# A change to a kernel

A Trainium2 kernel in raw Bass. Each change is traced through the code before it is run; then its result is given, and at the end why.

## The inputs

The reference program's inputs, by name, type and shape:

~~~text
L0_attn_x: float32 [4, 1024, 256]
L0_attn_qkv_w: float32 [256, 768]
L0_attn_qkv_b: float32 [768]
L0_attn_gate_w: float32 [256, 256]
L0_attn_gate_b: float32 [256]
L0_attn_ln_g: float32 [256]
L0_attn_ln_b: float32 [256]
L0_ffn_w_q: float32 [256, 512]
L0_ffn_w_k: float32 [256, 512]
L0_ffn_w_gate: float32 [256, 64]
L0_ffn_value_experts: float32 [8, 8, 256, 64]
L0_ffn_output_experts: float32 [8, 8, 64, 256]
L1_attn_Wq: float32 [256, 256]
L1_attn_bq: float32 [256]
L1_attn_Wk: float32 [256, 256]
L1_attn_bk: float32 [256]
L1_attn_Wv: float32 [256, 256]
L1_attn_bv: float32 [256]
L1_attn_Wo: float32 [256, 256]
L1_attn_bo: float32 [256]
L1_attn_dp_w1: float32 [256, 128]
L1_attn_dp_b1: float32 [128]
L1_attn_ln_g: float32 [128]
L1_attn_ln_b: float32 [128]
L1_attn_dp_w2: float32 [128, 1]
L1_attn_dp_b2: float32 [1]
L1_attn_g_w1: float32 [1, 16]
L1_attn_g_b1: float32 [16]
L1_attn_g_w2: float32 [16, 1]
L1_attn_g_b2: float32 [1]
L1_ffn_w1_w: float32 [1024, 256]
L1_ffn_w1_s: float32 [1024]
L1_ffn_w2_w: float32 [1024, 256]
L1_ffn_w2_s: float32 [1024]
L1_ffn_h1_w: float32 [1024, 1024]
L1_ffn_h1_s: float32 [1024]
L1_ffn_h2_w: float32 [1024, 1024]
L1_ffn_h2_s: float32 [1024]
L1_ffn_w3_w: float32 [256, 1024]
L1_ffn_w3_s: float32 [256]
~~~

## The kernel

This version passes the check below. Parts that the changes do not touch are left out, as marked.

~~~python
from collections import namedtuple
from contextlib import ExitStack
import numpy as np
import concourse.bass as bass
from concourse import mybir
ALU = mybir.AluOpType
ACT = mybir.ActivationFunctionType
F32 = mybir.dt.float32
F32R = mybir.dt.float32r
BF16 = mybir.dt.bfloat16
AX_X = mybir.AxisListType.X
P = 128
D = 256
KC = D // P
SEQS = 4
T = 1024
NT = T // P
HALF = 512
NH = T // HALF
# ... lines 20 to 31 left out
        def sb(name, shape, dt=F32):
            return ctx.enter_context(nc.sbuf_tensor("sb_" + name, shape, dt))
        self.ps = ctx.enter_context(nc.psum_tensor("sums", [P, 8 * HALF], F32))
# ... lines 35 to 43 left out
def bank(ps, n, lo=0, hi=HALF, rows=slice(0, P)):
    return ps[rows, n * HALF + lo:n * HALF + hi]
# ... lines 46 to 49 left out
        self.engine, self.sem, self.n = engine, sem, 0
# ... lines 51 to 61 left out
def inverse_sd(step, dve, m, r, var, sd):
    step(dve.reciprocal(r, sd))
    step(dve.tensor_tensor(sd, r, r, ALU.mult))
    step(dve.scalar_tensor_tensor(sd, var, m.eps[:, 0:1], sd, ALU.add, ALU.mult))
    step(dve.tensor_scalar(sd, sd, -0.5, 1.5, ALU.mult, ALU.add))
# ... lines 67 to 72 left out
        last = dve.bn_stats(m.stats[:, t, :], m.nx[:, t, :])
# ... lines 74 to 76 left out
        last = dve.bn_aggr(m.moments[:, t, :], m.stats[:, t, :])
# ... lines 78 to 112 left out
def copy_weights(sp, m):
    at = 0
    for given in m.weights_given:
        _p, c, n = given.shape
        sp.dma_start(m.weights_copy[:, at:at + c * n], given.rearrange("p c n -> p (c n)")).then_inc(m.weights_copied, 16)
        at += c * n
# ... lines 119 to 145 left out
PROJ1 = "x_in transposed xT_ready gate_mm qk_mm v_mm gate_read half_gate k_gated min_ready relu_ready exp_ready v_read qkT_ready chain"
ATTN1 = "score_mm score_copied masked out_mm den y_ready y_out rden" + FETCH
def layer1(nc, ctx, m, I, src, dst):
    sb = lambda name, shape, dt=F32: ctx.enter_context(nc.sbuf_tensor("l1_" + name, shape, dt))
# ... lines 150 to 175 left out
    with nc.Fori(0, SEQS) as b:
        with nc.Block() as block:
            s = s1
            @block.gpsimd
            def _(pool):
                clear(pool, s2)
                for j in range(2 * NG):
                    n, c = divmod(j // 2, KC)
                    pool.wait_ge(s.exp_ready, j + 1)
                    out = (kT if j % 2 == 0 else qT)[:, c, n * HALF:(n + 1) * HALF]
                    pool.wait_ge(s.relu_ready, j + 1)
                    pool.tensor_tensor(out, out, neg[:, j, :], ALU.add).then_inc(s.qkT_ready, 1)
# ... lines 188 to 217 left out
            def _(act):
                entry_copy(act, m, s, xT, affine=(lng, lnb))
                for g in range(NG):
# ... lines 221 to 224 left out
                    for j in (2 * g, 2 * g + 1):
                        act.wait_ge(s.min_ready, j + 1)
                        act.activation(neg[:, j, :], neg[:, j, :], ACT.Exp).then_inc(s.exp_ready, 1)
            @block.vector
            def _(dve):
                for g in range(NG):
                    n, c = divmod(g, KC)
                    cols = slice(n * HALF, (n + 1) * HALF)
                    dve.wait_ge(s.gate_read, g + 1)
                    dve.tensor_scalar(gate[:, g, :], gate[:, g, :], 0.5, 0.5, ALU.mult, ALU.add).then_inc(s.half_gate, 1)
                    dve.wait_ge(s.half_gate, g + 1)
                    dve.wait_ge(s.qk_mm, 2 * g + 1)
                    dve.scalar_tensor_tensor(kg[:, g, :], bank(m.ps, 4 + g % 2), bqkv[:, 2 + c:3 + c], gate[:, g, :],
                                             ALU.add, ALU.mult).then_inc(s.k_gated, 1)
                    dve.wait_ge(s.k_gated, g + 1)
                    dve.tensor_scalar(neg[:, 2 * g, :], kg[:, g, :], 0.0, None, ALU.min).then_inc(s.min_ready, 1)
                    dve.tensor_scalar(kT[:, c, cols], kg[:, g, :], 0.0, None, ALU.max).then_inc(s.relu_ready, 1)
                    dve.wait_ge(s.qk_mm, 2 * g + 2)
                    q = bank(m.ps, 6 + g % 2)
                    dve.tensor_scalar(neg[:, 2 * g + 1, :], q, bqkv[:, c:c + 1], 0.0, ALU.add, ALU.min).then_inc(s.min_ready, 1)
                    dve.tensor_scalar(qT[:, c, cols], q, bqkv[:, c:c + 1], 0.0, ALU.add, ALU.max).then_inc(s.relu_ready, 1)
                for t in range(NT):
                    dve.wait_ge(s.v_mm, t + 1)
                    dve.tensor_tensor(v[:, t, 0:D], bank(m.ps, t % 2, 0, D), bv[:, :], ALU.add).then_inc(s.v_read, 1)
        with nc.Block() as block:
# ... lines 250 to 259 left out
            def _(pe):
                for k in range(NT + 1):
                    if k < NT:
# ... lines 263 to 268 left out
                        last.then_inc(s.score_mm, 1)
# ... lines 270 to 279 left out
            def _(act):
                for k in range(NT):
                    if k == 4:
                        fetch_sd(act, m, s)
                    act.wait_ge(s.score_mm, k + 1)
                    act.copy(AT[:, k, k * P:T], bank(m.ps, 2 * (k % 2), k * P, T)).then_inc(s.score_copied, 1)
            @block.vector
            def _(dve):
                fetch_stats(dve, m, s)
                for t in range(NT):
# ... lines 290 to 292 left out
                    dve.tensor_scalar(den[:, t, 0:1], bank(m.ps, 4 + t % 2, D, D + 1), DEN_EPS, None, ALU.add).then_inc(s.den, 1)
# ... lines 294 to 296 left out
                    dve.scalar_tensor_tensor(y[:, t, :], bank(m.ps, 4 + t % 2, 0, D), den[:, t, 1:2], m.x[:, t, :],
                                             ALU.mult, ALU.add).then_inc(s.y_ready, 1)
# ... lines 299 to 305 left out
ATTN2 = ("qk_mm qk_hi qk_parts max_mm max_read shift_ready score_mm exp_ready pv_mm o_read den_read "
# ... lines 307 to 310 left out
def layer2(nc, ctx, m, I, src, dst):
    sb = lambda name, shape, dt=F32: ctx.enter_context(nc.sbuf_tensor("l2_" + name, shape, dt))
# ... lines 313 to 323 left out
    half = lambda odd: slice(DH0 * odd, DH0 * odd + DH0)
    vcol = lambda h: half(h % 2)
    den_row = lambda h: slice(DH0 * (1 - h % 2), DH0 * (1 - h % 2) + 1)
# ... lines 327 to 346 left out
    def gates_and_values(own):
        sb = lambda name, shape, dt=F32: own.enter_context(nc.sbuf_tensor("l2a_" + name, shape, dt))
# ... lines 349 to 352 left out
        VM = 6
# ... lines 354 to 360 left out
        with nc.Block() as block:
# ... lines 362 to 367 left out
            def _(pe):
# ... lines 369 to 375 left out
                for n, (h, t) in enumerate(order):
# ... lines 377 to 401 left out
            def _(dve):
                step = Chain(dve, s.chain)
                for t in range(NT):
                    cols = slice(t * P, (t + 1) * P)
                    dve.wait_ge(s.xT_ready, t + 1)
                    dve.tensor_copy(xhi[:, :, cols], xT[:, :, cols]).then_inc(s.x_hi, 1)
                    dve.wait_ge(s.x_hi, t + 1)
                    dve.tensor_tensor(xlo[:, :, cols], xT[:, :, cols], xhi[:, :, cols].bitcast(F32), ALU.subtract).then_inc(s.x_parts, 1)
# ... lines 410 to 412 left out
                step(dve.tensor_scalar(z[:, :], e[:, :], 1.0, None, ALU.add))
                step(dve.reciprocal(g[:, :], z[:, :]))
                step(dve.tensor_reduce(top[:, :], by_head(g), AX_X, ALU.max))
# ... lines 416 to 418 left out
                step(dve.tensor_reduce(win[:, :], by_head(first), AX_X, ALU.max))
# ... lines 420 to 422 left out
                for n, (h, t) in enumerate(order):
# ... lines 424 to 427 left out
                    at = (t * H0 + h) * NE
                    dve.tensor_tensor(vm[:, n % VM, :].rearrange("p (e k) -> p e k", e=NE),
                                      bank(m.ps, n % RING).rearrange("p (e k) -> p e k", e=NE),
                                      gm[:, at:at + NE].unsqueeze(2).to_broadcast([P, NE, DH0]), ALU.mult).then_inc(s.value_masked, 1)
                    if not pooled(n):
                        dve.wait_ge(s.value_masked, n + 1)
                        dve.tensor_reduce(vx[:, t, h, vcol(h)], vm[:, n % VM, :].rearrange("p (e k) -> p k e", e=NE),
                                          AX_X, ALU.add).then_inc(s.v_ready, 1)
            @block.gpsimd
            def _(pool):
# ... lines 438 to 446 left out
                for n, (h, t) in enumerate(order):
                    if t == 1 and 1 <= h < H0 - 1:
                        expert_lo(h + 1)
                    if pooled(n):
                        pool.wait_ge(s.value_masked, n + 1)
                        slot = vm[:, n % VM, :]
                        step(pool.tensor_tensor(slot[:, 0:256], slot[:, 0:256], slot[:, 256:512], ALU.add))
                        step(pool.tensor_tensor(slot[:, 0:128], slot[:, 0:128], slot[:, 128:256], ALU.add))
                        pool.tensor_tensor(vx[:, t, h, vcol(h)], slot[:, 0:64], slot[:, 64:128], ALU.add).then_inc(s.pool_v_ready, 1)
    def attention(own, b):
        sb = lambda name, shape, dt=F32: own.enter_context(nc.sbuf_tensor("l2b_" + name, shape, dt))
        RK = 4
        kst, qst, qlo = (sb(n, [P, RK, T], F32R) for n in ("kst", "qst", "qlo"))
# ... lines 460 to 466 left out
        through = lambda k: sum(kk <= k for kk, _lo, _hi in units)
        parts = [(kind, n) for kind in "kq" for n in range(NH)]
        part_at = {0: 0, 1: 1, 2: 2, 4: 3}
        MAX, PV, PROJ = 3, 5, 7
        def proj_bank(c, j):
            return PROJ if c else (PROJ, 0, 1, 2)[j]
        def max_bank(h, k):
            if h == 0:
                return PV if k % 2 else MAX
            return MAX + (k % 2 if k >= NT // 2 else 0)
        with nc.Block() as block:
# ... lines 478 to 488 left out
            def _(pe):
# ... lines 490 to 498 left out
                def maxima(h, k):
# ... lines 500 to 502 left out
                    if h and k <= NT // 2:
                        pe.wait_ge(s.max_read, NT * h + k)
                    elif k >= 2:
                        pe.wait_ge(s.max_read, NT * h + k - 1)
                    for lo, hi in halves(0, (t + 1) * P):
                        pe.matmul(bank(m.ps, max_bank(h, k), lo, hi), qst[:, h % RK, t * P:(t + 1) * P], kst[:, h % RK, lo:hi],
                                  start=True, stop=True)
                    pe.matmul(bank(m.ps, max_bank(h, k), t * P, (t + 1) * P), m.ident16[:, :], m.mask_qk[:, :],
                              start=False, stop=True, skip_group_check=True).then_inc(s.max_mm, 1)
                def scores(h, k):
                    for n, (kk, lo, hi) in enumerate(units, U * h):
# ... lines 514 to 517 left out
                        if n >= 3:
                            pe.wait_ge(s.exp_ready, n - 2)
                        out, keys = bank(m.ps, n % 3, 0, hi - lo), kst[:, h % RK, k * P:(k + 1) * P]
                        pe.matmul(out, keys, qst[:, h % RK, lo:hi], start=True, stop=False)
# ... lines 522 to 524 left out
                        pe.matmul(out, m.negones[:, :], shift[:, h % 2, lo:hi], start=False, stop=True).then_inc(s.score_mm, 1)
                def weighted(h, k):
                    pe.wait_ge(s.exp_ready, U * h + through(k))
                    if k == 0 and h:
                        pe.wait_ge(s.o_read, h)
# ... lines 530 to 533 left out
                    last.then_inc(s.pv_mm, 1)
# ... lines 535 to 550 left out
            def _(act):
                def exps(h, k):
                    for n, (kk, lo, hi) in enumerate(units, U * h):
                        if kk != k:
                            continue
                        act.wait_ge(s.score_mm, n + 1)
                        if NT * h + k >= 2:
                            act.wait_ge(s.pv_mm, NT * h + k - 1)
                        act.activation(prob[:, k % 2, lo:hi], bank(m.ps, n % 3, 0, hi - lo), ACT.Exp,
                                       scale=SCALE0).then_inc(s.exp_ready, 1)
                def hi_parts(c, j):
                    kind, n = parts[j]
                    cols = slice(n * HALF, (n + 1) * HALF)
                    act.wait_ge(s.qk_mm, 4 * c + j + 1)
                    if c >= 2:
                        act.wait_ge(s.score_mm, U * (2 * c - 2))
                    for odd in (0, 1):
                        got, slot = bank(m.ps, proj_bank(c, j), 0, HALF, half(odd)), (2 * c + odd) % RK
                        if kind == "k":
                            last = act.copy(kst[half(odd), slot, cols], got)
                        else:
                            for to in (0, 1):
                                last = act.copy(qst[half(to), slot, cols], got)
                    last.then_inc(s.qk_hi, 1)
                def den_out(h):
                    act.wait_ge(s.pv_mm, NT * (h + 1))
# ... lines 577 to 592 left out
            def _(dve):
                def lo_parts(c, j):
                    kind, n = parts[j]
                    cols = slice(n * HALF, (n + 1) * HALF)
                    dve.wait_ge(s.qk_hi, 4 * c + j + 1)
                    for odd in (0, 1):
                        got, slot = bank(m.ps, proj_bank(c, j), 0, HALF, half(odd)), (2 * c + odd) % RK
                        if kind == "k":
                            last = dve.tensor_tensor(kst[half(1 - odd), slot, cols], got, kst[half(odd), slot, cols].bitcast(F32),
                                                     ALU.subtract)
                        else:
                            for to in (0, 1):
                                last = dve.tensor_tensor(qlo[half(to), slot, cols], got, qst[half(odd), slot, cols].bitcast(F32),
                                                         ALU.subtract)
                    last.then_inc(s.qk_parts, 1)
                def head_out(h):
                    dve.wait_ge(s.pv_mm, NT * (h + 1))
                    dve.tensor_copy(oT[vcol(h), h // 2, :], bank(m.ps, PV, 0, T, vcol(h))).then_inc(s.o_read, 1)
                for step in range(H0 + 2):
                    h1, h2 = step - 1, step - 2
                    for k in range(NT):
                        if k == 0 and h2 >= 1:
                            head_out(h2 - 1)
                        if 0 <= h1 < H0:
                            t = NT - 1 - k
                            dve.wait_ge(s.max_mm, NT * h1 + k + 1)
                            dve.reduce_max(mx[:, h1, t:t + 1], bank(m.ps, max_bank(h1, k), 0, (t + 1) * P), AX_X).then_inc(s.max_read, 1)
# ... lines 620 to 625 left out
            def _(pool):
                clear(pool, s1)
                for h in range(H0):
                    if h >= 2:
                        pool.wait_ge(s.score_mm, U * (h - 1))
                    for k in range(NT):
                        t = NT - 1 - k
                        pool.wait_ge(s.max_read, NT * h + k + 1)
                        pool.tensor_scalar(shift[:, h % 2, t * P:(t + 1) * P], m.ident[:, :], mx[:, h, t:t + 1], None,
                                           ALU.mult).then_inc(s.shift_ready, 1)
    def output_experts(own, b):
        sb = lambda name, shape, dt=F32: own.enter_context(nc.sbuf_tensor("l2c_" + name, shape, dt))
# ... lines 638 to 641 left out
        RT, AHEAD = 4, 3
# ... lines 643 to 656 left out
        with nc.Block() as block:
# ... lines 658 to 689 left out
            def _(act):
                def expert_hi(c, j):
                    es = slice(j * EH, (j + 1) * EH)
# ... lines 693 to 718 left out
            def _(dve):
                step = Chain(dve, s.chain)
                def expert_lo(c, j):
                    es = slice(j * EH, (j + 1) * EH)
# ... lines 723 to 731 left out
                tiles = lambda x: x.rearrange("p (t n) -> p t n", t=NT)
                dve.tensor_copy(hilo[:, :, 0, :], tiles(gn_hi[:, :].bitcast(F32)))
                dve.tensor_tensor(hilo[:, :, 1, :], tiles(gn[:, :]), tiles(gn_hi[:, :].bitcast(F32)),
                                  ALU.subtract).then_inc(s.hilo_ready, 1)
                for i, (c, e, n) in enumerate(blocks):
# ... lines 737 to 748 left out
                        dve.wait_ge(weight_in[j % 2], 16 * (j // 2 + 1))
                        dve.tensor_tensor(word[:, j % 2, :], word[:, j % 2, :], rounded[:, j % 2, :].bitcast(F32),
                                          ALU.not_equal).then_inc(s.weight_compared, 1)
                    if i - 2 in check_at:
                        j = check_at[i - 2]
                        dve.wait_ge(s.weight_compared, j + 1)
                        dve.reduce_max(worst[:, j:j + 1], word[:, j % 2, :], AX_X).then_inc(s.weight_checked, 1)
                dve.wait_ge(s.weight_checked, CHECKS)
                dve.reduce_max(worst[:, CHECKS:], worst[:, 0:CHECKS], AX_X).then_inc(s.worst, 1)
                dve.wait_ge(s.worst, 1)
                dve.tensor_tensor(m.misfit[:, :], m.misfit[:, :], worst[:, CHECKS:], ALU.max).then_inc(s.worst, 1)
                dve.wait_ge(s.out_mm, len(blocks))
                for t in range(NT):
                    dve.tensor_tensor(m.x[:, t, :], m.x[:, t, :], m.ps[:, t * D:(t + 1) * D], ALU.add).then_inc(s.y_ready, 1)
            @block.tensor
            def _(pe):
                for t in range(NT):
                    last = pe.transpose(bank(m.ps, 4, t * H0, (t + 1) * H0), dens[:, t * P:(t + 1) * P], m.ident[0:H0, 0:H0])
                last.then_inc(s.dens_turned, 1)
                pe.wait_ge(s.hilo_ready, 1)
                for t in range(NT):
                    last = pe.transpose(bank(m.ps, 5, t * P, (t + 1) * P), hilo[:, t, :, :].rearrange("p a b -> p (a b)"),
                                        m.ident[:, :])
                    if t % 4 == 3:
                        last.then_inc(s.gmT_mm, 1)
                for i in range(len(blocks) + AHEAD):
                    if i < len(blocks):
                        c, e, n = blocks[i]
                        pe.wait_ge(s.gmT_ready, NH)
                        if i >= 4:
                            pe.wait_ge(s.routed, i - 3)
                        pe.matmul(bank(m.ps, 4 + i % 4), sel[:, c * NE + e, :], gmT[:, n * HALF:(n + 1) * HALF],
                                  start=True, stop=True).then_inc(s.mask_mm, 1)
                    if i >= AHEAD:
                        k = i - AHEAD
                        c, e, n = blocks[k]
                        pe.wait_ge(s.oe_lo, 2 * c + e // EH + 1)
                        pe.wait_ge(s.routed_lo, k + 1)
                        for j in range(HALF // P):
                            t, cols = n * (HALF // P) + j, slice(j * P, (j + 1) * P)
                            for r, w in ((rhi, ohi), (rhi, olo), (rlo, ohi)):
                                last = pe.matmul(m.ps[:, t * D:(t + 1) * D], r[:, k % RT, cols], w[:, c % 2, e, :],
                                                 start=(c == e == 0 and t % 2 == 0 and r is rhi and w is ohi),
                                                 stop=(c == H0 // 2 - 1 and e == NE - 1 and r is rlo), skip_group_check=True)
                        last.then_inc(s.out_mm, 1)
    with nc.Fori(0, SEQS) as b:
        with ExitStack() as own:
            gates_and_values(own)
        with ExitStack() as own:
            attention(own, b)
        with ExitStack() as own:
            output_experts(own, b)
# ... lines 801 to 807 stand in the diff
    GROUPS = H1 // G1
    R = 4 * DH1
    HPC = P // R
    QC = H1 // HPC
    HF = 128
    GF = 16
    wq, wk, wv, wo = sb("wq", [P, KC, D]), sb("wk", [P, KC, D]), sb("wv", [P, KC, D]), sb("wo", [P, KC, D])
    bq, bk, bv, bo = sb("bq", [P, KC]), sb("bk", [P, KC]), sb("bv", [P, D]), sb("bo", [P, D])
    w1 = sb("w1", [P, KC, HF])
    hv = sb("hv", [P, 4, HF])
    gv = sb("gv", [P, 3, GF])
    b2 = sb("b2", [P, 2])
    select = sb("select", [P, 2, 2, 4, P], F32R)
    identr = sb("identr", [P, P], F32R)
    krow = sb("krow", [P, 1])
    rowpick = sb("rowpick", [P, 2, P], BF16)
    rowmask_qk, rowmask_kq = sb("rowmask_qk", [P, 2, P], BF16), sb("rowmask_kq", [P, 2, P], BF16)
    qst, kst = sb("qst", [P, QC, T], F32R), sb("kst", [P, QC, T], F32R)
    vx = sb("vx", [P, NT, H1, 2 * DH1])
    ld = signals(nc, ctx, "l3_load", "weights ones select")
    s0 = signals(nc, ctx, "l3_first", FETCH)
    s1 = signals(nc, ctx, "l3_proj", PROJ3)
    s2 = signals(nc, ctx, "l3_attn", ATTN3)
    s3 = signals(nc, ctx, "l3_out", OUT3)
    sf = signals(nc, ctx, "l3_next", FETCH)
    with ExitStack() as own:
        given = own.enter_context(nc.sbuf_tensor("l3_select_given", [P, 2 * 2 * 4 * P], F32))
        given_pick = own.enter_context(nc.sbuf_tensor("l3_pick_given", [P, 2, P], F32))
        given_mask = own.enter_context(nc.sbuf_tensor("l3_mask_given", [P, 2, 2, P], F32))
        def load(sp):
            pairs = [(wq, "wq3"), (wk, "wk3"), (wv, "wv3"), (wo, "wo3"), (bq, "bq3"), (bk, "bk3"), (bv, "bv3"), (bo, "bo3"),
                     (w1, "w13"), (hv, "hv3"), (gv, "gv3"), (b2, "b23"), (krow, "krow3"), (given_pick, "rowpick3"),
                     (given_mask, "rowmask3")]
            for tile, name in pairs:
                sp.dma_start(tile[:], I[name]).then_inc(ld.weights, 16)
            sp.dma_start(given[:, :], I["select3"]).then_inc(ld.weights, 16)
            sp.wait_ge(ld.weights, 16 * (len(pairs) + 1))
        def prepare(dve):
            dve.memset(vx[:, :, :, :], 1.0).then_inc(ld.ones, 1)
            dve.wait_ge(ld.weights, 16 * 16)
            dve.tensor_copy(select[:, :, :, :, :].rearrange("p a b r n -> p (a b r n)"),
                            given[:, :]).then_inc(ld.select, 1)
            dve.tensor_copy(rowpick[:, :, :], given_pick[:, :, :]).then_inc(ld.select, 1)
            dve.tensor_copy(rowmask_qk[:, :, :], given_mask[:, 0, :, :]).then_inc(ld.select, 1)
            dve.tensor_copy(rowmask_kq[:, :, :], given_mask[:, 1, :, :]).then_inc(ld.select, 1)
            dve.tensor_copy(identr[:, :], m.ident[:, :]).then_inc(ld.select, 1)
        fetch_first(nc, m, s0, src[0], load, prepare)
    def projections(own):
        sb = lambda name, shape, dt=F32: own.enter_context(nc.sbuf_tensor("l3a_" + name, shape, dt))
        xT = sb("xT", [P, KC, T])
        RZ = 4
        z, zhi, zlo = sb("z", [P, RZ, HALF]), sb("zhi", [P, RZ, HALF], F32R), sb("zlo", [P, RZ, HALF], F32R)
# ... lines 860 to 864 left out
        items = [(c, n, kind) for c in range(KC) for n in range(NH) for kind in (0, 1)]
# ... lines 866 to 869 left out
        PROJ, HIDDEN, VALUE, WARM = 6, 4, 4, 8
        GELU_AFTER, G_GELU_AFTER, TANH_AFTER = 1, 2, 3
        def spread(j):
            c, n, kind = items[j // 2]
            at, first = 2 * (j % 2), 4 * c + 2 * (j % 2)
            return (m.ps[:, at * HALF:(at + 2) * HALF].rearrange("p (a n) -> p a n", a=2),
                    (kst if kind else qst)[:, first:first + 2, n * HALF:(n + 1) * HALF])
        s = s1
        with nc.Block() as block:
            @block.tensor
            def _(pe):
# ... lines 881 to 887 left out
                def project(i):
                    c, n, kind = items[i]
# ... lines 890 to 897 left out
                for i, (c, n, kind) in enumerate(items):
                    if i + 2 < len(items):
# ... lines 900 to 920 left out
                for _ in range(WARM):
                    pe.matmul(bank(m.ps, PROJ), select[:, 0, 0, 0, :], select[:, 0, 0, :, :], start=True, stop=True)
            @block.scalar
            def _(act):
# ... lines 925 to 927 left out
                def split(i):
                    c, n, kind = items[i]
# ... lines 930 to 938 left out
                for i in range(len(items)):
                    if i + 2 < len(items):
                        split(i + 2)
                    for j in (2 * i, 2 * i + 1):
                        if not by_vector(j):
                            act.wait_ge(s.stack_mm, j + 1)
                            got, to = spread(j)
                            if items[i][2]:
# ... lines 947 to 959 left out
            def _(pool):
# ... lines 961 to 963 left out
                for i in range(len(items)):
# ... lines 965 to 968 left out
            def _(dve):
                step = Chain(dve, s.chain)
                over_t = lambda row, w: row.unsqueeze(1).to_broadcast([P, NT, w])
                over_f = lambda col, w: col.unsqueeze(2).to_broadcast([P, NT, w])
                def stack(i):
                    j = 2 * i + 1
                    dve.wait_ge(s.stack_mm, j + 1)
                    got, to = spread(j)
                    if items[i][2]:
                        dve.tensor_scalar(to, got, krow[:, 0:1], None, ALU.add).then_inc(s.dve_stacked, 1)
                    else:
                        dve.tensor_copy(to, got).then_inc(s.dve_stacked, 1)
                def value(t):
                    dve.wait_ge(s.v_mm, t + 1)
                    dve.tensor_tensor(v[:, t, :], bank(m.ps, VALUE + t % 2, 0, D), bv[:, :], ALU.add).then_inc(s.v_read, 1)
                def gated(t):
                    dve.wait_ge(s.v_read, t + 1)
                    dve.tensor_scalar(vx[:, t, :, 0:DH1], v[:, t, :].rearrange("p (h k) -> p h k", h=H1), gate[:, t:t + 1],
                                      None, ALU.mult).then_inc(s.vx_ready, 1)
                dve.wait_ge(s.h_mm, NT)
                step(dve.tensor_tensor(h[:, :, :], bank(m.ps, HIDDEN, 0, NT * HF).rearrange("p (t f) -> p t f", t=NT),
                                       over_t(hv[:, 0, :], HF), ALU.add))
                for t in range(NT):
                    last = dve.bn_stats(st[:, t, :], h[:, t, :])
                step(last)
                for t in range(NT):
                    dve.bn_aggr(mom[:, t, :], st[:, t, :]).then_inc(s.var_ready, 1)
                dve.wait_ge(s.sd_ready, 1)
                inverse_sd(step, dve, m, r[:, :], mom[:, :, 1], sd[:, :])
                step(dve.tensor_tensor(h[:, :, :], h[:, :, :], over_f(mom[:, :, 0], HF), ALU.subtract))
                step(dve.tensor_tensor(h[:, :, :], h[:, :, :], over_f(r[:, :], HF), ALU.mult))
                step(dve.tensor_tensor(h[:, :, :], h[:, :, :], over_t(hv[:, 1, :], HF), ALU.mult))
                dve.tensor_tensor(h[:, :, :], h[:, :, :], over_t(hv[:, 2, :], HF), ALU.add).then_inc(s.hn_ready, 1)
                value(0)
                value(1)
                dve.wait_ge(s.gelu_ready, 1)
                step(dve.tensor_tensor(h[:, :, :], h[:, :, :], over_t(hv[:, 3, :], HF), ALU.mult))
                step(dve.tensor_reduce(drift[:, :], h[:, :, :], AX_X, ALU.add))
                step(dve.tensor_scalar(drift[:, :], drift[:, :], b2[:, 0:1], None, ALU.add))
                step(dve.tensor_tensor(g[:, :, :], over_f(drift[:, :], GF), over_t(gv[:, 0, :], GF), ALU.mult))
                dve.tensor_tensor(g[:, :, :], g[:, :, :], over_t(gv[:, 1, :], GF), ALU.add).then_inc(s.g_ready, 1)
                value(2)
                dve.wait_ge(s.g_gelu, 1)
                step(dve.tensor_tensor(g[:, :, :], g[:, :, :], over_t(gv[:, 2, :], GF), ALU.mult))
                dve.tensor_reduce(drift[:, :], g[:, :, :], AX_X, ALU.add).then_inc(s.gate_in, 1)
                for i in range(VECTOR_FROM, NT):
                    stack(i)
                    value(i)
                    if i == VECTOR_FROM:
                        dve.wait_ge(s.gate_ready, 1)
                        for t in range(VECTOR_FROM):
                            gated(t)
                    gated(i)
    def attention(own, oraw, b):
# ... lines 1023 to 1031 stand in the diff
        steps = [(c, k) for c, (g, n) in enumerate(chunks) for k in range(TPH * (n + 1))]
        tiles = [(u, t, lo, hi) for u, (p, n) in enumerate(subs) for t in range(TPH * n, TPH * n + TPH)
# ... lines 1034 to 1050 stand in the diff
            scored.append(scored[-1] + 2 * (hi - lo))
        peaked = [0]
        for _u, _t, lo, hi in tiles:
            peaked.append(peaked[-1] + hi - lo)
        first_pair = last_tile(1) + 1 + AHEAD
        begun = lambda c: scored[steps.index((c, 0))]
        needed = lambda c: peaked[min(last_tile(2 * c + 1) + 1 + AHEAD, len(tiles))]
        corners = [(0, peaked[first_pair]), (begun(2), needed(2)), (begun(3), needed(3)), (begun(5), needed(5)), (begun(6), needed(6)),
                   (begun(7), peaked[-1])]
        def wanted(x):
            for (x0, y0), (x1, y1) in zip(corners, corners[1:]):
                if x <= x1:
                    return y0 + (y1 - y0) * (x - x0) / (x1 - x0)
            return peaked[-1]
        tiles_to = [min(max(first_pair, sum(v < wanted(x) for v in peaked)), len(tiles)) for x in scored]
        finish_in = {steps.index((c, k)): c for c, k in steps if k == TPH * (chunks[c][1] + 1) - 1}
# ... lines 1067 to 1091 stand in the diff
                        pe.matmul(bank(m.ps, at, hi - lo - P, hi - lo), rowpick[rows(a), 0, :], rowmask_qk[rows(a), 0, :],
                                  start=False, stop=True, skip_group_check=True)
# ... lines 1094 to 1111 stand in the diff
                    lo, hi = span(c, k)
# ... lines 1113 to 1119 stand in the diff
                        pe.matmul(bank(m.ps, part % SCORE, 0, HPART), rowpick[rows(a), 0, :], rowmask_kq[rows(a), 0, 0:HPART],
                                  start=False, stop=True, skip_group_check=True)
                        last = pe.matmul(bank(m.ps, part % SCORE, 0, P), rowpick[rows(a), 1, :], rowmask_kq[rows(a), 1, :],
                                         start=False, stop=True, skip_group_check=True)
                    last.then_inc(s.score_mm, 1)
                def weighted(i):
                    c, k = steps[i]
                    g, n = chunks[c]
                    lo, hi = span(c, k)
                    pe.wait_ge(s.exp_ready, 4 * i + 4)
                    if k == 0 and c:
                        pe.wait_ge(s.o_read, c)
                    for h in range(G1):
                        last = pe.matmul(bank(m.ps, PV, lo - n * HALF, hi - n * HALF, slice(32 * h, 32 * h + 32)),
                                         vx[:, k, G1 * g + h, :], prob[:, i % RB, h // 2, h % 2, 0:hi - lo],
                                         start=(k == 0), stop=True, skip_group_check=True)
                    last.then_inc(s.pv_mm, 1)
                def maxima(i, a):
                    last = maxima_part(i, 1 - a)
# ... lines 1139 to 1146 stand in the diff
                    for a in range(2):
                        maxima(i, a)
                    for _ in range(WARM):
                        for a in range(2):
                            warm(a, a)
                for i in range(len(steps)):
                    now = list(range(tiles_to[i], tiles_to[i + 1]))
                    share = (now[:(len(now) + 1) // 2], now[(len(now) + 1) // 2:])
                    for j in range(2):
                        for a in range(2):
                            scores_part(i, j, a)
                            if share[j]:
                                maxima(share[j][0], a)
                            elif tiles_to[i] == len(tiles):
                                warm(MAX + 1 - a, 1 - a)
# ... lines 1162 to 1169 stand in the diff
                    weighted(i)
            @block.scalar
            def _(act):
                def out(c):
                    g, n = chunks[c]
                    act.wait_ge(s.pv_mm, steps.index((c, TPH * (n + 1) - 1)) + 1)
                    act.copy(oraw[:, g, n * HALF:(n + 1) * HALF], bank(m.ps, PV)).then_inc(s.o_read, 1)
                for i, (c, k) in enumerate(steps):
                    if i - LAG - 1 in finish_in:
                        out(finish_in[i - LAG - 1])
                    lo, hi = span(c, k)
                    for j in range(2):
                        for a in range(2):
                            part = 4 * i + 2 * j + a
                            act.wait_ge(s.score_mm, part + 1)
                            if i >= RB:
                                act.wait_ge(s.pv_mm, i - RB + 1)
                            act.activation(prob[:, i % RB, j, a, 0:hi - lo], bank(m.ps, part % SCORE, 0, hi - lo), ACT.Exp,
                                           scale=SCALE1).then_inc(s.exp_ready, 1)
# ... lines 1189 to 1215 stand in the diff
                clear(pool, s1)
    def output(own, oraw, b):
        sb = lambda name, shape, dt=F32: own.enter_context(nc.sbuf_tensor("l3c_" + name, shape, dt))
        y = sb("y", [P, NT, D])
        rden = sb("rden", [P, 2, H1])
        o = sb("o", [P, 2, D])
        oT = sb("oT", [P, 2, KC, P])
        s = s3
        with nc.Block() as block:
            @block.tensor
            def _(pe):
                for step in range(NT + 2):
                    if step < NT:
                        t = step
                        if t >= 2:
                            pe.wait_ge(s.o_ready, t - 1)
                        for g in range(GROUPS):
                            last = pe.transpose(bank(m.ps, t % 2, g * P, (g + 1) * P), oraw[:, g, t * P:(t + 1) * P], m.ident[:, :])
                        last.then_inc(s.turned, 1)
                    if 1 <= step <= NT:
                        t = step - 1
                        pe.wait_ge(s.o_ready, t + 1)
                        if t >= 2:
                            pe.wait_ge(s.oT_ready, t - 1)
                        for c in range(KC):
                            last = pe.transpose(bank(m.ps, 2 + t % 2, c * P, (c + 1) * P), o[:, t % 2, c * P:(c + 1) * P], m.ident[:, :])
                        last.then_inc(s.turned_back, 1)
                    if step >= 2:
                        t = step - 2
                        pe.wait_ge(s.oT_ready, t + 1)
                        if t >= 2:
                            pe.wait_ge(s.y_ready, t - 1)
                        for c in range(KC):
                            last = pe.matmul(bank(m.ps, 4 + t % 2, 0, D), oT[:, t % 2, c, :], wo[:, c, :],
                                             start=(c == 0), stop=(c == KC - 1))
                        last.then_inc(s.out_mm, 1)
            @block.scalar
            def _(act):
                fetch_sd(act, m, sf)
                for t in range(NT):
                    act.wait_ge(s.turned_back, t + 1)
                    if t >= 2:
                        act.wait_ge(s.out_mm, t - 1)
                    act.copy(oT[:, t % 2, :, :], bank(m.ps, 2 + t % 2, 0, D).rearrange("p (c q) -> p c q", c=KC)).then_inc(s.oT_ready, 1)
            @block.vector
            def _(dve):
                dve.tensor_tensor(m.x[:, :, :], m.x[:, :, :], bo[:, :].unsqueeze(1).to_broadcast([P, NT, D]), ALU.add).then_inc(s.bias_added, 1)
                for step in range(NT + 2):
                    if step < NT:
                        t = step
                        heads = bank(m.ps, t % 2).rearrange("p (h k) -> p h k", h=H1)
                        dve.wait_ge(s.turned, t + 1)
# ... lines 1268 to 1273 left out
                    if step >= 2:
# ... lines 1275 to 1277 left out
                        dve.tensor_tensor(y[:, t, :], bank(m.ps, 4 + t % 2, 0, D), m.x[:, t, :], ALU.add).then_inc(s.y_ready, 1)
# ... lines 1279 to 1302 left out
def layer4(nc, ctx, m, I, src, dst):
    sb = lambda name, shape, dt=F32: ctx.enter_context(nc.sbuf_tensor("l4_" + name, shape, dt))
# ... lines 1305 to 1314 left out
    def load(sp):
        sp.wait_ge(m.weights_copied, 16 * len(WEIGHTS4))
        at = 0
        for weight, come, (_name, c, n) in zip(weights, arrived, WEIGHTS4):
            sp.dma_start(weight[:, :, :].rearrange("p c n -> p (c n)").bitcast(F32),
                         m.weights_copy[:, at:at + c * n]).then_inc(come, 16)
            at += c * n
# ... lines 1322 to 1326 left out
    with nc.Block() as block:
        @block.vector
        def _(dve):
            dve.wait_ge(ld.total, 1)
            dve.tensor_copy(flag[:, :], bank(m.ps, 0, 0, 1, slice(0, 1))).then_inc(ld.flag_ready, 1)
        @block.tensor
        def _(pe):
            pe.matmul(bank(m.ps, 0, 0, 1, slice(0, 1)), m.misfit[:, :], ones[:, :], start=True,
                      stop=True).then_inc(ld.total, 1)
    def net(own, b):
        sb = lambda name, shape, dt=F32: own.enter_context(nc.sbuf_tensor("l4a_" + name, shape, dt))
        xhi, xlo = sb("xhi", [P, KC, T], F32R), sb("xlo", [P, KC, T], F32R)
        uhi, ulo = sb("uhi", [P, 2, HC, HALF], F32R), sb("ulo", [P, 2, HC, HALF], F32R)
        RT = 3
# ... lines 1341 to 1346 left out
        RB = 6
        def at(n, stage, o):
# ... lines 1349 to 1351 left out
        def slot(n, stage):
            return (3 * n + stage) % 2
        with nc.Block() as block:
            @block.tensor
            def _(pe):
                entry_transpose(pe, m, s)
                misfit = pe.value_load(flag[0:1, 0:1])
                def wait_free(i):
                    n, r = divmod(i - RB, per_n)
# ... lines 1361 to 1364 left out
                def run(passes):
                    def product(i, w, kc, o, hi, lo, ready=None):
                        if i >= RB:
                            wait_free(i)
                        for c in range(kc):
                            if ready is not None:
                                pe.wait_ge(s.h_ready, ready + c + 1)
                            for part in (hi, lo):
                                last = passes(bank(m.ps, i % RB), w[:, c, o * P:(o + 1) * P], part(c), c == 0 and part is hi,
# ... lines 1374 to 1378 left out
                    for n in range(NH):
                        cols = slice(n * HALF, (n + 1) * HALF)
                        for o in range(HC):
                            for j, w in enumerate((w1, w2)):
                                product(at(n, 0, o) + j, w, KC, o, lambda c: xhi[:, c, cols], lambda c: xlo[:, c, cols])
                        for stage, w in ((1, h1), (2, h2)):
                            u = slot(n, stage - 1)
                            pe.wait_ge((ld.h1_in, ld.h2_in)[stage - 1], 16)
                            for o in range(HC):
                                product(at(n, stage, o), w, HC, o, lambda c: uhi[:, u, c, :], lambda c: ulo[:, u, c, :],
                                        ready=chunk(n, stage - 1, 0) if o == 0 else None)
                        u = slot(n, 2)
# ... lines 1391 to 1407 left out
            def _(act):
# ... lines 1409 to 1413 left out
                def hi_part(n, stage, o, ready, count):
                    act.wait_ge(ready, count)
                    k = chunk(n, stage, o)
                    act.copy(uhi[:, slot(n, stage), o, :], made[:, k % RT, :]).then_inc(s.hi_ready, 1)
                for n in range(NH):
                    for o in range(HC + 1):
                        if o < HC:
                            i, k = at(n, 0, o), HC * n + o
# ... lines 1422 to 1424 left out
                            act.activation(sil[:, k % 2, :], bank(m.ps, i % RB), ACT.Silu,
# ... lines 1426 to 1428 left out
                    for stage in (1, 2):
                        for o in range(HC):
                            i, k = at(n, stage, o), chunk(n, stage, o)
                            act.wait_ge(s.mm, i + 1)
                            act.wait_ge(s.h_ready, k - RT + 1)
                            act.activation(made[:, k % RT, :], bank(m.ps, i % RB), ACT.Gelu,
# ... lines 1435 to 1441 left out
            def _(dve):
# ... lines 1443 to 1447 left out
                def outputs(n):
                    for j in range(OUTS):
# ... lines 1450 to 1453 left out
                        step(dve.tensor_tensor(m.x[:, t, :], made[:, j % RT, 0:D], m.x[:, t, :], ALU.add))
# ... lines 1455 to 1467 left out
                for t in range(NT):
                    dve.wait_ge(s.x_hi, t + 1)
                    cols = slice(t * P, (t + 1) * P)
                    dve.tensor_tensor(xlo[:, :, cols], bank(m.ps, t % ENTRY_BANKS, 0, D).rearrange("p (c q) -> p c q", c=KC),
                                      xhi[:, :, cols].bitcast(F32), ALU.subtract).then_inc(s.xT_ready, 1)
                dve.wait_ge(s.x_copied, 1)
                dve.wait_ge(ld.scales_in, 32)
                for n in range(NH):
                    for o in range(HC + 1):
                        if o < HC:
                            i, k = at(n, 0, o) + 1, chunk(n, 0, o)
# ... lines 1479 to 1482 left out
                            dve.scalar_tensor_tensor(made[:, k % RT, :], bank(m.ps, i % RB), scale[:, 1, o:o + 1],
                                                     sil[:, (HC * n + o) % 2, :], ALU.mult, ALU.mult).then_inc(s.mul_ready, 1)
                        if o >= 1:
                            split(chunk(n, 0, o - 1), slot(n, 0), o - 1)
# ... lines 1487 to 1489 left out
                    for stage in (1, 2):
                        for o in range(HC):
                            split(chunk(n, stage, o), slot(n, stage), o)
# ... lines 1493 to 1515 left out
        sb = lambda name, shape, dt=F32: ctx.enter_context(nc.sbuf_tensor("sb_" + name, shape, dt))
# ... lines 1517 to 1589 left out
        for kind, lo in ((0, copy == 1), (1, copy == 3)):
# ... lines 1591 to 1615 left out
def kernel(**inputs):
    import concourse.bacc as bacc
    from concourse.bass_utils import run_bass_kernel_spmd
    given = {name: np.asarray(a) for name, a in inputs.items()}
    arrays = {"tokens": given["L0_attn_x"].reshape(SEQS * T, D), **constants(), **layout1(given), **layout2(given),
              **layout3(given), **layout4(given)}
    arrays = {name: np.ascontiguousarray(a) for name, a in arrays.items()}
    nc = bacc.Bacc("TRN2", target_bir_lowering=False, num_devices=1)
    I = {name: nc.dram_tensor(name, a.shape, mybir.dt.from_np(a.dtype), kind="ExternalInput").ap() for name, a in arrays.items()}
# ... lines 1625 to 1629 left out
~~~

## The check

Each version is built for the chip and then run in the instruction-level simulator with its race detector on. The run must end, and the outputs must be finite and agree with the reference within bounds. A version can fail by a data race, a semaphore race, a deadlock, NaN or inf, wrong values, a read of memory that it has not written, or a refusal by the build. The simulator fills memory that was never written with NaN and refuses most reads of bytes that still belong to an earlier tile. The race detector takes semaphore waits and drains, with what follows from them, as order. Queue order serves between TensorE's matmuls and transposes, except in the row-tile case below; on another engine it does not order a compute instruction's write after an earlier compute instruction's read, whatever the distance. It also counts as data races, when nothing orders them, two engines on one PSUM bank and 32-partition quadrant, reads included; two matmuls from different row tiles of one tiling mode into one bank and quadrant; and two Pool instructions in which different Q7 cores both read or both write the same 16 partitions, the cores being counted from each operand's start partition. A wait on an engine's compute instruction covers its earlier compute instructions. Most reads of SBUF or PSUM bytes last written under another tensor's name are refused, padding included.

## Change 1, to the kernel above

~~~diff
--- before.py
+++ after.py
@@ -801,7 +801,7 @@
     return ld, s0, s1, s2, s3
 PROJ3 = ("transposed xT_ready x_copied qk_mm z_ready lo_ready stack_mm act_stacked dve_stacked h_mm v_mm v_read chain var_ready sd_ready hn_ready gelu_ready drift_ready "
          "g_ready g_gelu gate_in gate_ready vx_ready")
-ATTN3 = "blank max_mm max_read combined turned shifted score_mm exp_ready pv_mm o_read"
+ATTN3 = "max_mm max_read combined shifted score_mm exp_ready pv_mm o_read"
 OUT3 = "bias_added turned rden o_ready turned_back oT_ready out_mm y_ready y_out"
 def layer3(nc, ctx, m, I, src, dst):
     sb = lambda name, shape, dt=F32: ctx.enter_context(nc.sbuf_tensor("l3_" + name, shape, dt))
@@ -1023,9 +1023,9 @@
         sb = lambda name, shape, dt=F32: own.enter_context(nc.sbuf_tensor("l3b_" + name, shape, dt))
         s = s2
         TPH = HALF // P
-        LAG, AHEAD, RB, WARM = 2, 2, 5, 2
-        peak = sb("peak", [P, 2, TPH, 2, R], F32R)
-        low, high = sb("low", [P, 2, TPH, 2]), sb("high", [P, 2, TPH, 2])
+        LAG, AHEAD, RB, WARM, CARRIES = 2, 4, 5, 2, 8
+        peak = sb("peak", [P, 2, 2, TPH], F32R)
+        low, high = sb("low", [P, 2, 2, TPH]), sb("high", [P, 2, 2, TPH])
         prob = sb("prob", [P, RB, 2, 2, HALF])
         chunks = [(0, 0), (1, 0), *((g, 1) for g in range(GROUPS)), (2, 0), (3, 0)]
         subs = [(2 * g + j, n) for g, n in chunks for j in range(2)]
@@ -1034,17 +1034,8 @@
                  for lo, hi in halves(0, (t + 1) * P)]
         span = lambda c, k: (max(k * P, chunks[c][1] * HALF), (chunks[c][1] + 1) * HALF)
         last_tile = lambda u: max(i for i, tile in enumerate(tiles) if tile[0] == u)
-        turn_after = {min(last_tile(u) + AHEAD, len(tiles) - 1): u for u in range(len(subs) - 1)}
         combined_to = lambda u: sum(subs[uu][1] for uu in range(u + 1))
-        last_turn = len(subs) - 1
-        tile_slot, turn_slot = {}, {}
-        for i in range(len(tiles)):
-            tile_slot[i] = len(tile_slot) + len(turn_slot)
-            if i in turn_after:
-                turn_slot[turn_after[i]] = len(tile_slot) + len(turn_slot)
-        turn_slot[last_turn] = len(tile_slot) + len(turn_slot)
-        tile_in = {slot: i for i, slot in tile_slot.items()}
-        turn_in = {slot: u for u, slot in turn_slot.items()}
+        carried = lambda u: 16 * CARRIES * (u + 1)
         scored = [0]
         for c, k in steps:
             lo, hi = span(c, k)
@@ -1067,25 +1058,31 @@
         SCORE, PV, MAX = 3, 3, 4
         def rows(a):
             return slice(R * a, R * a + R)
-        def max_pair(slot):
-            return m.ps[:, (MAX + 2 * (slot % 2)) * HALF:(MAX + 2 * (slot % 2) + 2) * HALF].rearrange("p (a n) -> p a n", a=2)
+        def max_pair(i):
+            return m.ps[:, (MAX + 2 * (i % 2)) * HALF:(MAX + 2 * (i % 2) + 2) * HALF].rearrange("p (a n) -> p a n", a=2)
         with nc.Block() as block:
             @block.sync
             def _(sp):
                 fetch_load(sp, m, sf, src[(b + 1) % SEQS])
+                for u, (p, n) in enumerate(subs):
+                    if n:
+                        sp.wait_ge(s.combined, combined_to(u))
+                    else:
+                        sp.wait_ge(s.max_read, last_tile(u) + 1)
+                    for a in range(2):
+                        for j in range(TPH):
+                            at = n * HALF + j * P
+                            sp.dma_start(qst[R * a + R // 2:R * a + R // 2 + 1, p, at:at + P].bitcast(F32),
+                                         peak[:, u % 2, a, j:j + 1].bitcast(F32)).then_inc(s.shifted, 16)
+                    sp.wait_ge(s.shifted, carried(u))
             @block.tensor
             def _(pe):
-                def wait_slot(slot):
-                    if slot - 2 in turn_in:
-                        pe.wait_ge(s.shifted, turn_in[slot - 2] + 1)
-                    elif slot >= 2:
-                        pe.wait_ge(s.max_read, tile_in[slot - 2] + 1)
                 def maxima_part(i, a):
                     u, t, lo, hi = tiles[i]
                     p, n = subs[u]
-                    slot = tile_slot[i]
-                    wait_slot(slot)
-                    at = MAX + 2 * (slot % 2) + a
+                    if i >= 2:
+                        pe.wait_ge(s.max_read, i - 1)
+                    at = MAX + 2 * (i % 2) + a
                     last = pe.matmul(bank(m.ps, at, 0, hi - lo), qst[rows(a), p, t * P:(t + 1) * P], kst[rows(a), p, lo:hi],
                                      start=True, stop=True)
                     if hi == (t + 1) * P:
@@ -1094,18 +1091,6 @@
                         last = pe.matmul(bank(m.ps, at, hi - lo - HPART, hi - lo), rowpick[rows(a), 1, :],
                                          rowmask_qk[rows(a), 1, HPART:P], start=False, stop=True, skip_group_check=True)
                     return last
-                def turn(u):
-                    p, n = subs[u]
-                    slot = turn_slot[u]
-                    wait_slot(slot)
-                    if n:
-                        pe.wait_ge(s.combined, combined_to(u))
-                    else:
-                        pe.wait_ge(s.max_read, last_tile(u) + 1)
-                    for j in range(TPH):
-                        last = pe.matmul(bank(m.ps, MAX + 2 * (slot % 2), j * P, (j + 1) * P),
-                                         peak[:, u % 2, j, :, :].rearrange("p a r -> p (a r)"), identr[:, :], start=True, stop=True)
-                    last.then_inc(s.turned, 1)
                 def scores_part(i, j, a):
                     c, k = steps[i]
                     p, n = subs[2 * c + j]
@@ -1113,7 +1098,7 @@
                     part = 4 * i + 2 * j + a
                     if part >= SCORE:
                         pe.wait_ge(s.exp_ready, part - SCORE + 1)
-                    pe.wait_ge(s.shifted, 2 * c + j + 1)
+                    pe.wait_ge(s.shifted, carried(2 * c + j))
                     last = pe.matmul(bank(m.ps, part % SCORE, 0, hi - lo), kst[rows(a), p, k * P:(k + 1) * P],
                                      qst[rows(a), p, lo:hi], start=True, stop=True)
                     if k // TPH == n:
@@ -1139,8 +1124,6 @@
                     if a == 0:
                         return
                     last.then_inc(s.max_mm, 1)
-                    if i in turn_after:
-                        turn(turn_after[i])
                 def warm(at, a):
                     pe.matmul(bank(m.ps, at), select[rows(a), 0, 0, 0, :], select[rows(a), 0, 0, :, :], start=True, stop=True)
                 for i in range(tiles_to[0]):
@@ -1162,8 +1145,6 @@
                         for t in share[j][1:]:
                             for a in range(2):
                                 maxima(t, a)
-                    if now and now[-1] == len(tiles) - 1:
-                        turn(last_turn)
                     if i >= LAG:
                         weighted(i - LAG)
                 for i in range(len(steps) - LAG, len(steps)):
@@ -1189,27 +1170,18 @@
                 out(len(chunks) - 1)
             @block.vector
             def _(dve):
-                dve.memset(peak[:, :, :, :, :].bitcast(F32), 0.0).then_inc(s.blank, 1)
-                dve.wait_ge(s.blank, 1)
-                def shifted(u):
-                    p, n = subs[u]
-                    slot, cols = turn_slot[u], slice(n * HALF, (n + 1) * HALF)
-                    dve.wait_ge(s.turned, u + 1)
-                    dve.tensor_tensor(qst[:, p, cols], bank(m.ps, MAX + 2 * (slot % 2)), qst[:, p, cols].bitcast(F32),
-                                      ALU.add).then_inc(s.shifted, 1)
                 for i, (u, t, lo, hi) in enumerate(tiles):
                     p, n = subs[u]
-                    slot = tile_slot[i]
-                    out = (peak[:, u % 2, t % TPH, :, R // 2] if n == 0 else (low if lo == 0 else high)[:, u % 2, t % TPH, :])
+                    out = (peak if n == 0 else low if lo == 0 else high)[:, u % 2, :, t % TPH]
+                    if n == 0 and u >= 2:
+                        dve.wait_ge(s.shifted, carried(u - 2))
                     dve.wait_ge(s.max_mm, i + 1)
-                    dve.reduce_max(out, max_pair(slot)[:, :, 0:hi - lo], AX_X).then_inc(s.max_read, 1)
+                    dve.reduce_max(out, max_pair(i)[:, :, 0:hi - lo], AX_X).then_inc(s.max_read, 1)
                     if n and i == last_tile(u):
                         dve.wait_ge(s.max_read, i + 1)
-                        dve.tensor_tensor(peak[:, u % 2, :, :, R // 2], low[:, u % 2, :, :], high[:, u % 2, :, :],
+                        dve.wait_ge(s.shifted, carried(u - 2))
+                        dve.tensor_tensor(peak[:, u % 2, :, :], low[:, u % 2, :, :], high[:, u % 2, :, :],
                                           ALU.max).then_inc(s.combined, 1)
-                    if i in turn_after:
-                        shifted(turn_after[i])
-                shifted(last_turn)
                 fetch_stats(dve, m, sf)
             @block.gpsimd
             def _(pool):
~~~

### Trace

1. Hunks in order.
- ATTN3 loses `blank` and `turned`.
- Constants: `AHEAD` goes 2→4 and `CARRIES = 8` is new. `peak` becomes `[P, 2, 2, TPH]`, and `low`/`high` become (parity, a, tile).
- The slot and turn tables go; `carried(u)` = 128(u+1).
- `max_pair` and the maxima banks are indexed by tile i: banks 4,5 for even i, 6,7 for odd i.
- SP gains eight DMAs per sub, from `peak`, each into one row of `qst`, with `shifted` += 16 each.
- PE: `wait_slot` becomes `max_read >= i - 1`; `turn` and both of its calls go; scores wait on `carried`.
- DVE: the memset and `shifted(u)` go; `shifted` waits are added before `peak` writes.

2. Sizes. `spread` indexes up to `4*c + 4` with c ≤ 1, so QC = 8. That fits H1 = 16, DH1 = 16, R = 64, HPC = 2, and G1 = 4 from `32 * h`. `chunks` is (0,0),(1,0),(0,1),(1,1),(2,1),(3,1),(2,0),(3,0). Subs 0–3 have n=0, 4–11 have n=1, 12–15 have n=0. An n=0 sub has four tiles, of widths 128, 256, 384, 512. Assuming `halves` cuts at 512, an n=1 sub has eight tiles and sums to 3328. Tiles number 32 + 64 = 96; sub 12 is tiles 80–83, sub 13 is 84–87, sub 14 is 88–91, sub 15 is 92–95.

3. The new DMA. Does its semaphore arithmetic hold? Two a times four j is 8 DMAs, 128 per sub, and `sp.wait_ge(s.shifted, carried(u))` stops SP before the next sub. No later DMA can therefore fill an earlier count. The Trainium skill's DMA page warns about sharing one semaphore between in-flight transfers; here every wait asks for the full total of the batch, so that closes.
The destination is [1,128] and the source [128,1], with 128 fp32 elements each side, in element order partition q → column q. SBUF to SBUF is legal for DMA. Whether the builder insists on equal shapes is not shown. The F32 bitcast into an F32R tile also occurs in layer 4's `load`. `peak` is written as F32R by DVE, so the carried bits are already rounded.

4. Value. Old: `qst` plus the turned maxima, zero outside row R//2. New: row R//2 is overwritten. They agree if that row of `qst` is zero beforehand; `select3` is left out. R//2 = 32 of 64 with three 16-row products needed makes a spare row plausible. No contradiction is printed.

5. Reads of `qst` against the DMA write. Maxima for sub u read `qst[rows(a), p, t*P...]`, in the half n only. SP waits `max_read >= last_tile(u) + 1`, or `combined`, which follows `dve.wait_ge(s.max_read, i + 1)`. Each reduce waited `max_mm`, so the matmul reads are finished before the write. Scores wait `carried(2 * c + j)`. Ordered both ways.

6. `peak` reuse, by parity. Sub 2 writes tile 8 after `carried(0)`; sub 4 combines after `carried(2)`; sub 12 writes after `carried(10)`. Closed by those waits. `low`/`high` in sub 6 overwrite what combine(4) read, on the same engine, and the check wants a real order. PE tile 32 waits `max_read >= 31`, a reduce of sub 5 issued after combine(4); DVE then waits `max_mm >= 33`. The chain covers combine(4).

7. Deadlock. Tile counts from `wanted`: start max(12, 12) = 12, and chunk 0 needs 8. At begun(1) = 2560, wanted = 3840 + (13184 − 3840)/2 = 8512, peaked[24] = 8448, so 25 tiles against 16 needed. begun(2): 36 against 32. begun(3): 52 against 48. begun(4): wanted 26432, 68 against 64. begun(5): 84 against 80. begun(6): 92 against 88. begun(7): 96 against 96. DVE's waits on `carried(u - 2)` need only reduces and combines already issued. No cycle appears, provided `fetch_load`, left out, does not wait inside this block.

8. Maxima bank reuse. Tile i shares banks with i−2; `pe.wait_ge(s.max_read, i - 1)` means tile i−2 has been reduced. Good for tiles. Does anything else write banks 4–7? `warm(MAX + 1 - a, 1 - a)` does: bank 5 for a=0, bank 4 for a=1. It runs `elif tiles_to[i] == len(tiles)`, when the share is empty.

9. Which steps run that warm? In chunk 6 the steps add 1024, 768, 512, 256. begun(6) = 31744 maps to peaked[92] = 35584, and begun(7) = 34304 maps to peaked[96] = 36864.
- Step (6,1), x = +1024: wanted = 35584 + 512 = 36096. peaked[94] = 35968 is below it, peaked[95] = 36352 is not, so tiles_to = 95.
- Step (6,2), x = +1792: wanted = 35584 + 896 = 36480, above 36352, so tiles_to = 96.
So step (6,1) has `now = [95]`, share ([95], []). At j=0 it issues `maxima(95, 0)` and `maxima(95, 1)`. At j=1 the share is empty but tiles_to is 95, so no warm. Step (6,2) has no tiles and warms from its first score part on.

10. What has PE waited for by then? Tile 95 waited `max_read >= 94`, which covers the reduce of tile 93. Tile 94 is even, so it sits in banks 4,5, and its reduce raises `max_read` to 95. Does a later PE wait cover it?
- Score parts of chunk 6 wait `carried(12)` and `carried(13)`: SP waited `max_read >= 84` and `>= 88`. Not enough.
- `exp_ready` comes from ScalarE, which waits only `score_mm` and `pv_mm` (and in `out`, `pv_mm`). None of these involves DVE.
- `weighted` waits `exp_ready` and `o_read`, again ScalarE.
- `carried(14)` and `carried(15)` are waited first in chunk 7, two steps too late.
In the old code `turn(last_turn)` ran right after the last tile and waited `max_read >= last_tile(u) + 1` = 96, so every reduce preceded the warm. That call is removed and no wait took its place.

11. So at step (6,2) the warm matmul writes bank 5 across its output partitions, and at a=1 bank 4, while DVE's `reduce_max(out, max_pair(94)...)` on banks 4,5 is ordered neither before nor after. Tile 94 is also held back by `carried(13)`, a DMA batch, though PE waits on that too; nothing after it ties PE to that reduce. The Trainium skill's PSUM page calls for a semaphore between engines on one bank and quadrant, reads included. A warm that lands early could also overwrite the tile 94 maxima before they are read.

12. Remaining places. The earlier WARM loop uses banks 0,1, as the scores do, on the PE queue. The semaphore names removed have no printed users left. Removing the memset is sound: every (a, j) element of `peak` is written by a reduce or a combine before SP reads it.

13. Weighing. The warm on banks 4,5 is unordered on every schedule of steps (6,2) and (6,3), so the detector should report a data race. A builder refusal of the [1,128]/[128,1] DMA, or a value change from row R//2, is possible but unsupported by the printed lines. Forecast: a PSUM race between PE's warm matmul and DVE's reduce of tile 94.

Verdict before the run: it fails with a data race (chance of passing: 6 in 100).

### Result

The version failed with a data race.

~~~text
PsumBankConflict: PSUM bank conflict (core 0): PE WRITE(sums) and the earlier DVE READ(sums) both use PSUM bank 5, partitions 0-31, and nothing orders them: the earlier instruction is DVE instruction #2137 and engine PE is only synchronized with DVE instructions through #2136.
Prior Instruction I-9019 : DVE TensorReduce wait:S[l3_attn_max_mm]>=95 out=[dt.float32r@l3b_peak_set+10:[[16, 128], [4, 2]]] in=[dt.float32@sums_set+2048:[[4096, 128], [512, 2], [1, 384]]] op=AluOpType.max axis=AxisListType.X  update:S[l3_attn_max_read]++1
Current Instruction I-8026 :  PE Matmult out=[dt.float32@sums_set+2560:[[4096, 128], [1, 512]]] in=[dt.float32r@l3_select_set+131072:[[2048, 64], [1, 512]], dt.float32r@l3_select_set+131072:[[2048, 64], [1, 128]]] start_tensor_calc=True stop_tensor_calc=True tile_size=(64, 128) tile_position=(64, 0) 
~~~

## Trying a fix

Steps 10 and 11 found this. DVE #2137, on `max_mm` >= 95, is tile 94's reduce; #2136 is as far as PE is synchronized with DVE. The matmul into bank 5 is the warm. It needs a `max_read` wait, which the removed `turn(last_turn)` supplied.

~~~diff
--- before.py
+++ after.py
@@ -1142,4 +1142,5 @@
                                 maxima(share[j][0], a)
                             elif tiles_to[i] == len(tiles):
+                                pe.wait_ge(s.max_read, len(tiles))
                                 warm(MAX + 1 - a, 1 - a)
                         for t in share[j][1:]:
~~~

The wait for `max_read` >= 96 puts every reduce, tile 94's included, before any warm into banks 4 and 5. All maxima are issued by then, and the last reduces need only `carried(13)`, whose batch needs 88 reduces, so no cycle forms. Later warms meet a wait already satisfied. The remaining risk is a value error if row R//2 of `qst` was not zero, or a fault in chunk 7 that the stop hid. Chance of passing: 88 in 100.

The patched version passed the check.

The run confirms that the wait closes the reported race and brings no deadlock, and that the values, with row R//2, stay right; the patched version was not run on a chip. It cures the fault and gives up none of the change. It asks for one reduce more than banks 4 and 5 need: 95 would do, since tile 95 uses banks 6 and 7. No other printed warm needs mending.

## Why change 1 failed

The PSUM page of the Trainium skill gives the rule: TensorE must not write a bank and quadrant while VectorE reads it, and the guard goes by bank and quadrant. Before the change, the turn after the last tile held PE until all 96 reduces were done. A run on a chip could go wrong: an overlap is a `PSUM_COLLISION` with wrong reads, and an early warm would overwrite unread maxima. Whether they overlap there was not run.

The trace in hindsight. Step 10 decided it, with the counts of step 9, and the message agrees with both. Step 4 rested on `select3`, left out, and step 3 left the [1,128] from [128,1] copy open. The patched version keeps both, so the build accepts the copy and the values are right in the simulator. Step 7's assumption about `fetch_load` brought no deadlock in the patched version.

To carry over. When a change removes a PE block that also waited for another engine's reads, look at what PE writes next into those PSUM banks, filler matmuls included, and count whether a remaining wait covers the last read.
